# A change to a kernel

A Trainium2 kernel in Tile for eight cores. Each change is traced through the code before it is run; then its result is given, and at the end why.

## The inputs

From the reference program:

~~~python
kernel_name = 'mk_xattn_ffn_d1_seqx_r4_246e97'
~~~

The reference program's inputs, by name, type and shape, before any split over the cores:

~~~text
x: bfloat16 [2, 1024, 256]
ctx_1024: bfloat16 [2, 77, 256]
L0_xattn_Wq: bfloat16 [256, 256]
L0_xattn_bq: bfloat16 [256]
L0_xattn_Wk: bfloat16 [256, 256]
L0_xattn_bk: bfloat16 [256]
L0_ffn_Wr: bfloat16 [256, 8]
L0_ffn_W1: bfloat16 [8, 256, 1024]
L0_ffn_b1: bfloat16 [8, 1024]
L0_ffn_W2: bfloat16 [8, 1024, 256]
L0_ffn_b2: bfloat16 [8, 256]
~~~

## The kernel

This version passes the check below.

~~~python
from concourse import mybir
import concourse.bass as bass
BF = mybir.dt.bfloat16
F32 = mybir.dt.float32
I16 = mybir.dt.int16
I32 = mybir.dt.int32
ALU = mybir.AluOpType
ACTF = mybir.ActivationFunctionType
AX = mybir.AxisListType
NC8 = ("core_a", "core_b", "hbm")
L = 77
C = 96
E = 8
def input_shard_spec():
    return {"x": (None, NC8, None)}
def kernel(tc, ins, outs):
    nc = tc.nc
    x, ctx = ins["x"], ins["ctx_1024"]
    Wq, bq, Wk, bk = (ins["L0_xattn_" + n] for n in ("Wq", "bq", "Wk", "bk"))
    Wr, W1, b1, W2, b2 = (ins["L0_ffn_" + n] for n in ("Wr", "W1", "b1", "W2", "b2"))
    out = outs[0]
    V, S, G, T = nc.vector, nc.scalar, nc.gpsimd, nc.tensor
    groups = [list(range(8))]
    with (
        tc.sbuf_pool(name="sb", bufs=1) as sb,
        tc.psum_pool(name="psy", bufs=1) as psy,
        tc.psum_pool(name="ps", bufs=6) as ps,
    ):
        cnt = [0]
        def sbt(shape, dt, name):
            return sb.tile(shape, dt, name=name)
        def pst(shape, dt=F32):
            cnt[0] += 1
            return ps.tile(shape, dt, tag="ps", name=f"ps{cnt[0]}")
        def scopy(o, i):
            S.activation(o, i, ACTF.Copy)
        ms = tc.manual_schedule()
        ms.__enter__()
        xt = sbt([128, 2, 256], BF, "xt")
        ct = sbt([L, 2, 256], BF, "ct")
        wq = sbt([128, 2, 256], BF, "wq")
        wk = sbt([128, 2, 256], BF, "wk")
        wr = sbt([128, 2, 8], BF, "wr")
        rqk = sbt([4, 128], BF, "rqk")
        rb1 = sbt([64, 128], BF, "rb1")
        b2r = sbt([8, 256], BF, "b2r")
        w1 = [sbt([128, 2, 1024], BF, f"w1_{e}") for e in range(E)]
        w2 = [sbt([128, 8, 256], BF, f"w2_{e}") for e in range(E)]
        nc.sync.dma_start(out=xt[:], in_=x.rearrange("b t d -> t b d"))
        nc.scalar.dma_start(out=wk[:], in_=Wk.rearrange("(k p) d -> p k d", p=128))
        nc.sync.dma_start(out=wq[:], in_=Wq.rearrange("(k p) d -> p k d", p=128))
        nc.scalar.dma_start(out=ct[:], in_=ctx.rearrange("b t d -> t b d"))
        nc.sync.dma_start(out=rqk[0:2, :], in_=bq.rearrange("(k p) -> k p", p=128))
        nc.scalar.dma_start(out=rqk[2:4, :], in_=bk.rearrange("(k p) -> k p", p=128))
        for e in range(E):
            nc.sync.dma_start(out=w1[e][:], in_=W1[e].rearrange("(k p) f -> p k f", p=128))
            nc.sync.dma_start(out=w2[e][:], in_=W2[e].rearrange("(k p) d -> p k d", p=128))
            if e == 1:
                nc.sync.dma_start(out=b2r[:], in_=b2[:, :])
        ident = sbt([128, 128], BF, "ident")
        ones = sbt([128, 128], BF, "ones")
        zeros = sbt([128, 128], BF, "zeros")
        pw = sbt([128, 2], F32, "pw")
        mean_w = sbt([128, 128], BF, "mean_w")
        eights = sbt([128, 128], BF, "eights")
        w8f = sbt([128, 8], F32, "w8f")
        w8r = sbt([1, 8], BF, "w8r")
        upper8 = sbt([128, 128], BF, "upper8")
        slot = sbt([128, E, C], I16, "slot")
        wrc = sbt([128, 2, 8], F32, "wrc")
        wrh = sbt([128, 2, 2, 9], BF, "wrh")
        V.memset(ones[:], 1.0)
        V.memset(zeros[:], 0.0)
        V.memset(pw[:], -0.5)
        V.memset(mean_w[:], 1.0 / 256)
        V.memset(eights[:], 8.0)
        V.memset(wrh[:, 0, :, 8:9], -1.0 / 256)
        V.memset(wrh[:, 1, :, 8:9], 0.0)
        G.affine_select(out=ident[:], in_=ones[:], compare_op=ALU.is_equal, fill=0.0,
                        base=0, pattern=[[-1, 128]], channel_multiplier=1)
        nc.gpsimd.dma_start(out=wr[:], in_=Wr.rearrange("(k p) e -> p k e", p=128))
        nc.gpsimd.dma_start(out=rb1[:], in_=b1.rearrange("e (k p) -> (e k) p", p=128))
        G.iota(w8f[:], pattern=[[-1, 8]], base=8, channel_multiplier=0,
               allow_small_or_imprecise_dtypes=True)
        G.tensor_copy(w8r[:], w8f[0:1, :])
        G.affine_select(out=upper8[:], in_=eights[:], compare_op=ALU.is_gt, fill=0.0,
                        base=0, pattern=[[1, 128]], channel_multiplier=-1)
        def warm(n):
            pw_ = pst([128, 64])
            for _ in range(n):
                T.matmul(pw_[:], ones[:], ones[:, 0:64], start=True, stop=True)
        fin = sbt([128, 2, 256], BF, "fin")
        fall = sbt([128, 8, 2, 256], BF, "fall")
        st = sbt([128, 2, 6], F32, "st")
        mv = sbt([128, 2, 2], F32, "mv")
        ve = sbt([128, 2], F32, "ve")
        r1 = sbt([128, 2], F32, "r1")
        xn = sbt([128, 2, 256], BF, "xn")
        xT = sbt([128, 2, 2, 128], BF, "xT")
        A = sbt([128, 2, 256], BF, "A")
        ctxT = sbt([128, 2, 2, L], BF, "ctxT")
        bqk = sbt([128, 4], BF, "bqk")
        b1c = sbt([128, 64], BF, "b1c")
        uv = sbt([128, 4], F32, "uv")
        vb = sbt([128, 2, 128], BF, "vb")
        M = sbt([128, 2, 2, L], BF, "M")
        xnT = sbt([128, 2, 2, 128], BF, "xnT")
        warm(36)
        for b in range(2):
            V.bn_stats(st[:, b], xt[:, b])
        for b in range(2):
            V.bn_aggr(mv[:, b], st[:, b])
        V.tensor_scalar(ve[:], mv[:, :, 1], 1e-5, None, ALU.add)
        G.tensor_tensor(r1[:], ve[:], pw[:], ALU.pow)
        px = pst([128, 2, 2, 128], BF)
        for b in range(2):
            for k in range(2):
                T.transpose(px[:, b, k, :], xt[:, b, k * 128:(k + 1) * 128], ident[:])
        scopy(xT[:], px[:])
        warm(10)
        pas = [None, None]
        for m in (1, 0):
            pas[m] = pst([128, 256])
            for k in range(2):
                T.matmul(pas[m][:], wk[:, k, m * 128:(m + 1) * 128], wq[:, k, :], start=(k == 0), stop=(k == 1))
        V.tensor_scalar(A[:, 1, :], pas[1][:], 1.0 / 32, None, ALU.mult)
        S.activation(A[:, 0, :], pas[0][:], ACTF.Copy, scale=1.0 / 32)
        pr = pst([128, 4], BF)
        T.transpose(pr[:], rqk[:], ident[:4, :4])
        pc = pst([128, 2, 2, L + 1], BF)
        for k in range(2):
            for b in range(2):
                T.transpose(pc[:, k, b, 0:L], ct[:, b, k * 128:(k + 1) * 128], ident[:L, :L])
        scopy(ctxT[:], pc[:, :, :, 0:L])
        pwr = pst([128, 8])
        for k in range(2):
            T.matmul(pwr[:], mean_w[:], wr[:, k, :], start=(k == 0), stop=(k == 1))
        V.tensor_copy(bqk[:], pr[:])
        puv = pst([128, 4])
        for m in range(2):
            for k in range(2):
                T.matmul(puv[:, m:m + 1], wk[:, k, m * 128:(m + 1) * 128], bqk[:, k:k + 1], start=(k == 0), stop=(k == 1))
        for m in range(2):
            for k in range(2):
                T.matmul(puv[:, 2 + m:3 + m], wq[:, k, m * 128:(m + 1) * 128], bqk[:, 2 + k:3 + k], start=(k == 0), stop=(k == 1))
        G.tensor_scalar(xn[:, 1], xt[:, 1], mv[:, 1, 0:1], r1[:, 1:2], ALU.subtract, ALU.mult)
        V.tensor_scalar(xn[:, 0], xt[:, 0], mv[:, 0, 0:1], r1[:, 0:1], ALU.subtract, ALU.mult)
        V.tensor_scalar(uv[:], puv[:], 1.0 / 32, None, ALU.mult)
        V.tensor_tensor(wrc[:], wr[:], pwr[:].unsqueeze(1).to_broadcast([128, 2, 8]), ALU.subtract)
        V.tensor_copy(wrh[:, 0, :, 0:8], wrc[:])
        V.tensor_tensor(wrh[:, 1, :, 0:8], wrc[:], wrh[:, 0, :, 0:8], ALU.subtract)
        G.tensor_copy(vb[:], uv[:, 0:2].unsqueeze(2).to_broadcast([128, 2, 128]))
        warm(4)
        pxn = pst([128, 2, 2, 128], BF)
        for k in range(2):
            T.transpose(pxn[:, 0, k, :], xn[:, 0, k * 128:(k + 1) * 128], ident[:])
        pm = pst([128, 2, 2, L])
        for m in range(2):
            for k in range(2):
                T.matmul(pm[:, m, :, :], A[:, k, m * 128:(m + 1) * 128], ctxT[:, k, :, :], start=(k == 0), stop=(k == 1))
        for k in range(2):
            T.transpose(pxn[:, 1, k, :], xn[:, 1, k * 128:(k + 1) * 128], ident[:])
        S.activation(M[:, 0], pm[:, 0], ACTF.Identity, bias=uv[:, 2:3])
        S.activation(M[:, 1], pm[:, 1], ACTF.Identity, bias=uv[:, 3:4])
        V.tensor_copy(xnT[:], pxn[:])
        G.iota(slot[:], pattern=[[-1, E], [8, C]], base=8, channel_multiplier=0)
        g = sbt([L, 2, 2, 9], BF, "g")
        pg = pst([L, 2, 9])
        for b in range(2):
            for i in range(4):
                k, h_ = i // 2, i % 2
                T.matmul(pg[:, b, :], ctxT[:, k, b, :], wrh[:, h_, k, :], start=(i == 0), stop=(i == 3))
        warm(6)
        psc = pst([128, 2, L])
        for b in range(2):
            for k in range(2):
                T.matmul(psc[:, b], xnT[:, b, k, :], M[:, k, b, :], start=(k == 0), stop=False)
            for k in range(2):
                T.matmul(psc[:, b], vb[:, k, :], ctxT[:, k, b, :], start=False, stop=(k == 1))
        nmx = sbt([128, 2], F32, "nmx")
        Pe = sbt([128, 2, L], F32, "Pe")
        P = sbt([128, 2, L], BF, "P")
        sm = sbt([128, 2], F32, "sm")
        rs = sbt([128, 2], F32, "rs")
        PT = sbt([L, 2, 128], BF, "PT")
        V.tensor_copy(g[:, 0], pg[:])
        V.tensor_reduce(nmx[:], psc[:], AX.X, ALU.max, negate=True)
        V.tensor_tensor(g[:, 1], pg[:], g[:, 0], ALU.subtract)
        for b in range(2):
            S.activation(Pe[:, b], psc[:, b], ACTF.Exp, bias=nmx[:, b:b + 1], accum_out=sm[:, b:b + 1])
        pys = [psy.tile([128, 256], F32, name=f"py{b}") for b in range(2)]
        for b in range(2):
            T.matmul(pys[b][:], ident[:], xt[:, b], start=True, stop=False, skip_group_check=True)
        plg = pst([128, 2, 9])
        T.matmul(plg[:], zeros[:], ones[:, 0:18], start=True, stop=False, skip_group_check=True)
        for b in range(2):
            for i in range(4):
                k, h_ = i // 2, i % 2
                T.matmul(plg[:, b], xT[:, b, k, :], wrh[:, h_, k, :], start=False, stop=False, skip_group_check=True)
        warm(18)
        V.reciprocal(rs[:], sm[:])
        V.tensor_tensor(P[:], Pe[:], rs[:].unsqueeze(2).to_broadcast([128, 2, L]), ALU.mult)
        ppt = pst([L, 2, 128], BF)
        for b in range(2):
            T.transpose(ppt[:, b], P[:, b], ident[:])
        V.tensor_copy(PT[:], ppt[:])
        warm(6)
        for b in range(2):
            for h_ in range(2):
                T.matmul(plg[:, b], PT[:, b], g[:, h_, b, :], start=False, stop=(h_ == 1), skip_group_check=True)
        for b in range(2):
            T.matmul(pys[b][:], PT[:, b], ct[:, b, :], start=False, stop=False, skip_group_check=True)
        warm(20)
        lm = sbt([128, 2], F32, "lm")
        ew = sbt([128, 2, 8], F32, "ew")
        code = sbt([128, 2], F32, "code")
        oh = sbt([128, 2, 8], BF, "oh")
        ohr = sbt([128, 2, 8], F32, "ohr")
        pos = sbt([128, 2], F32, "pos")
        nmu = sbt([128, 2], F32, "nmu")
        mu = sbt([128, 2], F32, "mu")
        nmr = sbt([128, 1], F32, "nmr")
        lg = sbt([128, 2, 8], F32, "lg")
        sq = sbt([128, 256], F32, "sq")
        ssq = sbt([128, 2], F32, "ssq")
        ve2 = sbt([128, 2], F32, "ve2")
        r2 = sbt([128, 2], F32, "r2")
        h = sbt([128, 2, 256], BF, "h")
        nb2 = sbt([128, 2], F32, "nb2")
        el = sbt([128, 2, 8], F32, "el")
        pe = sbt([128, 2], F32, "pe")
        pmx = sbt([128, 2], F32, "pmx")
        ohg = sbt([128, 2, 8], BF, "ohg")
        Sm = sbt([128, 2, E, C], BF, "Sm")
        Sg = sbt([128, 2, E, C], BF, "Sg")
        V.tensor_copy(nmu[:], plg[:, :, 8])
        V.tensor_reduce(lm[:], plg[:, :, 0:8], AX.X, ALU.max)
        for b in range(2):
            S.activation(sq[:], pys[b][:], ACTF.Square, bias=nmu[:, b:b + 1], accum_out=ssq[:, b:b + 1])
        for b in range(2):
            V.scalar_tensor_tensor(ew[:, b], plg[:, b, 0:8], lm[:, b:b + 1], w8f[:], ALU.is_equal, ALU.mult)
        V.tensor_reduce(code[:], ew[:], AX.X, ALU.max)
        V.tensor_tensor(oh[:], w8f[:].unsqueeze(1).to_broadcast([128, 2, 8]),
                        code[:].unsqueeze(2).to_broadcast([128, 2, 8]), ALU.is_equal)
        V.tensor_scalar(mu[:], nmu[:], -1.0, None, ALU.mult)
        V.tensor_copy(lg[:], plg[:, :, 0:8])
        V.tensor_scalar(ve2[:], ssq[:], 1.0 / 256, 1e-5, ALU.mult, ALU.add)
        G.tensor_tensor(r2[:], ve2[:], pw[:], ALU.pow)
        prk = pst([128, 2, 8])
        T.matmul(prk[:], zeros[:], ones[:, 0:16], start=True, stop=False, skip_group_check=True)
        for b in range(2):
            T.matmul(prk[:, b], ones[0:1, :], w8r[:], start=False, stop=False, skip_group_check=True)
        T.matmul(prk[:, 1], eights[:], oh[:, 0], start=False, stop=False, skip_group_check=True)
        for b in range(2):
            T.matmul(prk[:, b], upper8[:], oh[:, b], start=False, stop=True, skip_group_check=True)
        warm(16)
        prb = pst([128, 64], BF)
        T.transpose(prb[:], rb1[:], ident[:64, :64])
        warm(24)
        for b in range(2):
            V.tensor_tensor_reduce(ohr[:, b], oh[:, b], prk[:, b], 1.0, 0.0, ALU.mult, ALU.add, pos[:, b:b + 1])
        for b in range(2):
            V.tensor_scalar(Sm[:, b], slot[:], pos[:, b:b + 1], None, ALU.is_equal)
        V.tensor_tensor(nmr[:], nmu[:, 1:2], r2[:, 1:2], ALU.mult)
        S.activation(h[:, 1], pys[1][:], ACTF.Identity, bias=nmr[:], scale=r2[:, 1:2])
        V.tensor_scalar(h[:, 0], pys[0][:], mu[:, 0:1], r2[:, 0:1], ALU.subtract, ALU.mult)
        V.scalar_tensor_tensor(nb2[:], lm[:], -1.0, r2[:], ALU.mult, ALU.mult)
        for b in range(2):
            S.activation(el[:, b], lg[:, b], ACTF.Exp, bias=nb2[:, b:b + 1], scale=r2[:, b:b + 1],
                         accum_out=pe[:, b:b + 1])
        V.tensor_copy(b1c[:], prb[:])
        hs = sbt([128, 2, E, C], BF, "hs")
        pds = {}
        for hf in range(2):
            for k in range(2):
                pd = pst([128, 4, C])
                pds[hf, k] = pd
                for b in range(2):
                    T.matmul(pd[:], h[:, b, k * 128:(k + 1) * 128], Sm[:, b, hf * 4:hf * 4 + 4, :],
                             start=(b == 0), stop=(b == 1))
        for k in range(2):
            V.tensor_copy(hs[:, k, 0:4, :], pds[0, k][:])
        STs = sbt([C, E, 2, 128], BF, "STs")
        ohT = sbt([8, 2, 128], BF, "ohT")
        def build_st(e0):
            pt_ = pst([C, 4, 2, 128], BF)
            for i in range(4):
                for b in range(2):
                    T.transpose(pt_[:, i, b, :], Sg[:, b, e0 + i, :], ident[:])
            scopy(STs[:, e0:e0 + 4], pt_[:])
        def b2_term():
            po_ = pst([8, 2, 128], BF)
            for b in range(2):
                T.transpose(po_[:, b, :], ohg[:, b], ident[:])
            scopy(ohT[:], po_[:])
            for b in range(2):
                T.matmul(pys[b][:], ohT[:, b, :], b2r[:], start=False, stop=False, skip_group_check=True)
        gls = {}
        osb = {}
        def mm1(e):
            gl = sb.tile([128, 8, C], BF, tag="gl", bufs=3, name=f"gl{e}")
            gls[e] = gl
            for hf in range(2):
                p1 = pst([128, 4, C])
                for j in range(4):
                    ft = hf * 4 + j
                    for k in range(2):
                        T.matmul(p1[:, j], w1[e][:, k, ft * 128:(ft + 1) * 128], hs[:, k, e, :],
                                 start=(k == 0), stop=(k == 1))
                z = sb.tile([128, 4, C], BF, tag="z", bufs=4, name=f"z{e}{hf}")
                V.tensor_tensor(z[:], p1[:], b1c[:, e * 8 + hf * 4:e * 8 + hf * 4 + 4].unsqueeze(2).to_broadcast([128, 4, C]), ALU.add)
                S.activation(gl[:, hf * 4:hf * 4 + 4], z[:], ACTF.Gelu)
        def mm2(e):
            p2 = pst([C, 256])
            for ft in range(8):
                T.matmul(p2[:], gls[e][:, ft], w2[e][:, ft, :], start=(ft == 0), stop=(ft == 7))
            o = sb.tile([C, 256], BF, tag="o", bufs=4, name=f"o{e}")
            osb[e] = o
            scopy(o[:], p2[:])
        def comb(e):
            for b in range(2):
                T.matmul(pys[b][:], STs[:, e, b, :], osb[e][:], start=False, stop=(e == E - 1),
                         skip_group_check=True)
        mm1(0)
        V.reciprocal(pmx[:], pe[:])
        for k in range(2):
            V.tensor_copy(hs[:, k, 4:8, :], pds[1, k][:])
        mm1(1)
        for b in range(2):
            V.tensor_scalar(ohg[:, b], oh[:, b], pmx[:, b:b + 1], None, ALU.mult)
            V.tensor_scalar(Sg[:, b], slot[:], pos[:, b:b + 1], pmx[:, b:b + 1], ALU.is_equal, ALU.mult)
        mm2(0)
        mm1(2)
        mm2(1)
        build_st(0)
        mm1(3)
        mm2(2)
        comb(0)
        comb(1)
        build_st(4)
        b2_term()
        for e in range(3, E):
            if e + 1 < E:
                mm1(e + 1)
            mm2(e)
            comb(e - 1)
        comb(E - 1)
        V.tensor_copy(fin[:, 0], pys[0][:])
        scopy(fin[:, 1], pys[1][:])
        ms.__exit__(None, None, None)
        with tc.collective(replica_groups=groups, shared_outs=[fall[:]], sems=1) as cc:
            (s2,) = cc.sems
            inc = cc.remote_dma_broadcast_einops(
                fall[:].rearrange("p r b d -> p r (b d)"), fin[:].rearrange("p b d -> p (b d)"),
                remote_sem=s2, repeat="R p f -> S p R f")
            cc.wait_inc(s2, inc, acquire=[fall[:]])
        for b in range(2):
            eng = nc.sync if b == 0 else nc.scalar
            eng.dma_start(out=out[b].rearrange("(r t) d -> t r d", t=128), in_=fall[:, :, b, :])
~~~

## The check

Each version is built for the chip and then run in the instruction-level simulator with its race detector on. The run must end, and the outputs must be finite and agree with the reference within bounds. A version can fail by a data race, a semaphore race, a deadlock, NaN or inf, wrong values, a read of memory that it has not written, or a refusal by the build. The simulator fills memory that was never written with NaN and refuses most reads of bytes that still belong to an earlier tile. Tile gives a tile its slot at its first write; tiles of one tag take their slots in the order in which the code first writes them, while other ready work may be reordered; a deadlock over slots is found when the kernel is built.

## Change 1, to the kernel above

~~~diff
--- before.py
+++ after.py
@@ -1,5 +1,6 @@
 from concourse import mybir
-import concourse.bass as bass
+from concourse.libnrt import PhysicalAddress, logical_to_physical_core_id
+from concourse.replica_groups import get_dma_mask_from_physical
 BF = mybir.dt.bfloat16
 F32 = mybir.dt.float32
 I16 = mybir.dt.int16
@@ -349,11 +350,21 @@
         scopy(fin[:, 1], pys[1][:])
         ms.__exit__(None, None, None)
         with tc.collective(replica_groups=groups, shared_outs=[fall[:]], sems=1) as cc:
-            (s2,) = cc.sems
-            inc = cc.remote_dma_broadcast_einops(
-                fall[:].rearrange("p r b d -> p r (b d)"), fin[:].rearrange("p b d -> p (b d)"),
-                remote_sem=s2, repeat="R p f -> S p R f")
-            cc.wait_inc(s2, inc, acquire=[fall[:]])
+            (s0,) = cc.sems
+            for arm in tc.SwitchCoreId([mybir.EngineType.Pool], n=128):
+                rank = arm.logical % 8
+                root = PhysicalAddress.from_phys(
+                    logical_to_physical_core_id(arm.logical - rank, arm.node_id_4), node_id=arm.pa.node_id)
+                mask = get_dma_mask_from_physical(arm.pa.phys, root.phys)
+                cc.remote_dma(
+                    fall[:, rank].rearrange("p b d -> p (b d)"), fin[:].rearrange("p b d -> p (b d)"),
+                    remote_sem=s0, pid=root.pnc, routing_id=root.rid, dma_engine_mask=mask)
+                if rank == 0:
+                    total = sum(
+                        get_dma_mask_from_physical(
+                            logical_to_physical_core_id(arm.logical + r, arm.node_id_4), root.phys).bit_count()
+                        for r in range(8))
+                    cc.wait_inc(s0, total, acquire=[fall[:]])
         for b in range(2):
             eng = nc.sync if b == 0 else nc.scalar
             eng.dma_start(out=out[b].rearrange("(r t) d -> t r d", t=128), in_=fall[:, :, b, :])
~~~

### Trace

1. Hunks in order.
 - Imports: `concourse.bass` goes; `PhysicalAddress`, `logical_to_physical_core_id` and `get_dma_mask_from_physical` arrive.
 - Collective: one `remote_dma_broadcast_einops` plus an unconditional `cc.wait_inc` becomes a `SwitchCoreId` on Pool with 128 arms. Each arm sends `fin` to `fall[:, rank]` at a root core, with a mask. Only the arm with `rank == 0` waits on `s0`.
 - Context, unchanged: the two final DMAs that read `fall[:, :, b, :]` into `out[b]`.
 - No PSUM bank, pool tag or compute instruction is touched.

2. Removed import. Is `bass` still used? The body takes `mybir`, `tc.sbuf_pool`, `tc.psum_pool`, `nc.*` and `ms`. No expression `bass.` remains, so no NameError arises.

3. Names of the new code. `arm.logical`, `arm.node_id_4`, `arm.pa.phys` and `arm.pa.node_id` come from the switch; `root` and `mask` are computed before use. `s0` is unpacked from `cc.sems` with `sems=1`, one element. The signatures lie outside the printed lines, so legality of the keyword arguments cannot be proved or refuted here.

4. Shapes. `fall` is [128, 8, 2, 256] BF; `fall[:, rank]` is [128, 2, 256], and the rearrange to "p (b d)" gives [128, 512]. `fin[:]` gives [128, 512] as well. Both are bf16, 1024 bytes per partition. Rank 0 lands at bytes 0..1023 of each row, rank 3 at 3072..4095, rank 7 at 7168..8191. The eight writes are disjoint and cover all 8192 bytes of the row. Each AP has its partitions in dim 0 and stays inside the tensor.

5. Who is the destination? For arm.logical = 0, rank = 0 and root is logical 0. For arm.logical = 3, rank = 3 and root is again 0. For arm.logical = 7, rank = 7, root 0. For arm.logical = 11, rank = 3 and root is 8, the first core of its own eight. So in a group of eight cores all writes go into the SBUF of a single core, the first. In the removed form, "R p f -> S p R f" sent every core's piece to all of them.

6. Semaphore count on the root. Each sender's mask comes from `get_dma_mask_from_physical(arm.pa.phys, root.phys)`. The wait sums `bit_count()` of the same function for logical + r, r = 0..7, with the same root. If one increment comes from each engine in the mask, the increments equal `total` term by term, including the root's self-send at r = 0. The Trainium skill's DMA page describes an increment per participating engine and says that only the full count means all data landed; here the wait asks for the complete sum over all senders, so sharing one semaphore among eight DMAs does not let it pass early. How `remote_dma` counts is not printed.

7. Could the senders write `fall` on the root before it is free? `fall` has its own name in a `bufs=1` pool and no earlier line reads or writes it; its first access is the collective. An early landing would overwrite nothing that the kernel uses.

8. Is `fin` complete before the send? `V.tensor_copy(fin[:, 0], pys[0][:])` and `scopy(fin[:, 1], pys[1][:])` stand before `ms.__exit__`, and `remote_dma` names `fin[:]` as its source, a dependency Tile tracks as it did for the broadcast. Nothing writes `fin` afterwards, so the unwaited send on a nonroot core has no later writer to race with.

9. Root's output. The rank-0 arm runs `cc.wait_inc(s0, total, acquire=[fall[:]])`, then the sync and scalar DMAs read `fall`. All eight pieces have landed, so `out` on core 0 holds the same values as before.

10. Nonroot outputs. The wait removed from seven cores was also the point after which their `fall` held data. Take core 3: which instruction writes core 3's `fall`? Its own send goes to `root.pnc`, core 0. Cores 0, 1, 2, 4..7 send to core 0 as well. No local engine writes `fall`: the only lines naming it are the allocation, `shared_outs`, the send's destination, the `acquire` of `cc.wait_inc` and the final DMAs. So on core 3 no byte of the 8192 per partition is ever written.

11. Is the final read guarded by rank? The loop `for b in range(2)` stands outside the switch and the collective block. `eng.dma_start(out=out[b]..., in_=fall[:, :, b, :])` therefore runs on every core. On cores 1..7 it copies never-written SBUF, filled with NaN, into `out`. This does not depend on schedule, engine order or semaphore timing.

12. Could that be harmless? Only if the outputs of cores 1..7 are not examined and the copy itself is not reported. The kernel declares only an input shard spec, and the passing version gave each core the complete `out`. Which cores' outputs are compared is not in the printed lines. The stated check asks for finite outputs and for no read of memory that was not written; seven cores break both by the same instruction.

13. Hang? Nonroot arms have no `cc.wait_inc`, and the root's wait matches eight sends that do not depend on it. No cycle appears.

14. Weighing. The address arithmetic, slices and count hold for the root. The certain fault is on cores 1..7: `fall` is unwritten and its NaN fill goes straight into `out`. The natural symptom is NaN in an output; a report as an unwritten read is the nearby alternative, since a plain DMA copy carries the fill through. A pass remains possible if only the first core's output counts. The forecast is a failure by NaN in the output.

Verdict before the run: it produces NaN or inf (chance of passing: 33 in 100).

### Result

The version read memory that it had not written, or went out of bounds.

~~~text
concourse.bass_interp.WorkerFailure: Worker process crashed during simulation: 2 (exit code 1), 8 (exit code 1)
Worker 2 raised RuntimeError: Attempt to read data for sbuf tensor fall_178 (id: 43) accessed memory that's uninitialized
(The other workers' errors are in this exception's `raised`, and on stderr.)
~~~

## Why change 1 failed

Another version passed the same check. Against the failing version:

~~~diff
--- before.py
+++ after.py
@@ -58,6 +58,7 @@
             nc.sync.dma_start(out=w2[e][:], in_=W2[e].rearrange("(k p) d -> p k d", p=128))
             if e == 1:
                 nc.sync.dma_start(out=b2r[:], in_=b2[:, :])
+        pid = nc.sync.partition_id()
         ident = sbt([128, 128], BF, "ident")
         ones = sbt([128, 128], BF, "ones")
         zeros = sbt([128, 128], BF, "zeros")
@@ -365,6 +366,6 @@
                             logical_to_physical_core_id(arm.logical + r, arm.node_id_4), root.phys).bit_count()
                         for r in range(8))
                     cc.wait_inc(s0, total, acquire=[fall[:]])
-        for b in range(2):
-            eng = nc.sync if b == 0 else nc.scalar
-            eng.dma_start(out=out[b].rearrange("(r t) d -> t r d", t=128), in_=fall[:, :, b, :])
+        with tc.If(pid == 0):
+            for b in range(2):
+                nc.sync.dma_start(out=out[b].rearrange("(r t) d -> t r d", t=128), in_=fall[:, :, b, :])
~~~

The change turns an all-to-all push into a gather on one core. In every arm the send targets `pid=root.pnc`, and `root` is built from `arm.logical - rank`: the first core of the eight. The old `repeat="R p f -> S p R f"` filled `fall` on every core, which protected the final DMAs. Now seven cores receive nothing, and no local line writes `fall`.

Yet `for b in range(2)` with `in_=fall[:, :, b, :]` stands outside the switch and runs everywhere. `cc.wait_inc` only announces a count; a reader after the join waits for the largest total over the arms, and the join pads the others up. So on a nonroot core nothing hangs, and the DMA reads unwritten SBUF. The simulator refuses such a read; the message names `fall_178` on worker 2. Worker 8's error is not printed; likely the same.

The repair's `pid = nc.sync.partition_id()` and `tc.If(pid == 0)` confine both DMAs to the root. That removes the bad read, a cure rather than a silencing; it leaves `out` unwritten on the other cores, which the check evidently accepts.

On a chip (not run) the copy would put stale SBUF bytes into seven `out` buffers that the passing version leaves unwritten; by the code only the checker objects, if core 0's `out` alone is used.

The trace in hindsight. The cause was right, reached in steps 5, 10 and 11; the symptom was not. Step 11, "it copies never-written SBUF, filled with NaN, into `out`", and step 14, "The natural symptom is NaN in an output", are false: the simulator refused the read itself. Step 14 did name that alternative, but its ground for ranking it second, "a plain DMA copy carries the fill through", is false for the same reason. So is step 12's "seven cores break both by the same instruction": the refused read ends the run before any NaN is stored. Step 14's "A pass remains possible if only the first core's output counts" is false as well: the repair passed while writing only core 0's `out`, and this version still failed, because the read itself is reported.

Step 1, "Only the arm with `rank == 0` waits on `s0`", is false: that line only announces `total`, and the later reader of `fall` waits. Step 10, "The wait removed from seven cores", is false: the reader after the join still waits for the largest total, met there by padding.

Step 6 rested on how `remote_dma` counts, left out; step 12's doubt about which cores' `out` matters is settled, since the passing version writes only core 0's. Offsets up to 8191 recount correctly.

To carry over. When an all-core broadcast becomes a send to one root, find on each nonroot core who writes the buffer that later unconditional DMAs read; an unwritten buffer is stopped at the read in the simulator, before any NaN reaches an output.
